# A change to a kernel

A Trainium2 kernel in raw Bass. Each change is traced through the code before it is run; then its result is given, and at the end why.

## The inputs

From the reference program:

~~~python
kernel_name = 'mk_gnn_ffn_d2_gnn_r16_1f9b7b'
~~~

The reference program's inputs, by name, type and shape:

~~~text
x: float32 [625, 768]
src: int32 [10000]
dst: int32 [10000]
edge_type_34: int32 [10000]
L0_gnn_W1: float32 [768, 768]
L0_gnn_a_src1: float32 [8, 96]
L0_gnn_a_dst1: float32 [8, 96]
L0_gnn_b1: float32 [768]
L0_gnn_W2: float32 [768, 768]
L0_gnn_a_src2: float32 [1, 768]
L0_gnn_a_dst2: float32 [1, 768]
L0_gnn_b2: float32 [768]
L0_ffn_router_w: float32 [8, 768]
L0_ffn_w1: float32 [8, 768, 192]
L0_ffn_b1: float32 [8, 192]
L0_ffn_w2: float32 [8, 192, 768]
L0_ffn_b2: float32 [8, 768]
L1_gnn_W_rel: float32 [34, 768, 768]
L1_gnn_W_root: float32 [768, 768]
L1_gnn_b_rgcn: float32 [768]
L1_gnn_W_gcn: float32 [768, 768]
L1_gnn_b_gcn: float32 [768]
L1_ffn_router_w: float32 [8, 768]
L1_ffn_probe_w: float32 [24, 768]
L1_ffn_router_emb: float32 [8, 24]
L1_ffn_fatigue: float32 [8]
L1_ffn_energy: float32 [8]
L1_ffn_w_fast1: float32 [8, 768, 192]
L1_ffn_w_slow1: float32 [8, 768, 192]
L1_ffn_h_fast1: float32 [8, 768, 192]
L1_ffn_m_gate1: float32 [8]
L1_ffn_b1: float32 [8, 192]
L1_ffn_w_fast2: float32 [8, 192, 768]
L1_ffn_w_slow2: float32 [8, 192, 768]
L1_ffn_h_fast2: float32 [8, 192, 768]
L1_ffn_m_gate2: float32 [8]
L1_ffn_b2: float32 [8, 768]
~~~

## The kernel

This version passes the check below. Parts that the changes do not touch are left out, as marked.

~~~python
import concourse.bass as bass
from concourse import mybir
import itertools
from contextlib import ExitStack, contextmanager
FP32, FP16, BF16, I32 = (mybir.dt.float32, mybir.dt.float16, mybir.dt.bfloat16, mybir.dt.int32)
ALU = mybir.AluOpType
ACT = mybir.ActivationFunctionType
AX = mybir.AxisListType
N, C = 625, 768
E_EDGES = 10000
P, NT = 125, 5
PP = P + 1
KC = C // 128
HC = C // 2
EP, EJ = 125, 80
REL = 34
W_SCALE = 64.0
T1 = REL + E_EDGES // 128
T1 += T1 % 2
UN = 4
# ... lines 21 to 27 left out
XW = 2 * HALF
# ... lines 29 to 33 left out
FH = F // 2
EARLY_CUTS = 4
FTILES = (2 * N + EXP * 127) // 128
class Tally:
    def __init__(self, sem):
        self.sem, self.base, self.n = sem, 0, 0
# ... lines 40 to 48 left out
        self.base, self.n = i * per + start, 0
        yield
        assert self.n == per, (self.n, per)
        self.base, self.n = 0, start + per * times
def chain(eng, tally):
    def link(ins):
        tally.up(ins)
        eng.wait_ge(tally.sem, tally.value())
# ... lines 57 to 75 left out
    def sb(self, name, shape, dt, ctx=None):
        return (ctx or self.ctx).enter_context(self.nc.sbuf_tensor(name, shape, dt))
    def pb(self, name, shape, dt=FP32, ctx=None):
        return (ctx or self.ctx).enter_context(self.nc.psum_tensor(name, shape, dt))
def edge_phase(K):
    nc, ins = K.nc, K.ins
    with ExitStack() as ctx:
        sb = lambda n, s, d: K.sb(n, s, d, ctx)
        edges_in = sb("edges_in", [EP, 3, EJ], I32)
        srcf, dstf, etf, key = (sb(n, [EP, EJ], FP32) for n in ("srcf", "dstf", "etf", "key"))
        record = K.table["record"]
        empty = sb("empty", [128, 4 * T1], FP32)
# ... lines 88 to 92 left out
        lane = K.table["lane"]
        tri = sb("tri", [EP, EP], FP32)
        ones = sb("ones", [EP, 128], FP32)
        GJ = REL * EJ
# ... lines 97 to 100 left out
        S = sb("S", [EP, 2, GJ], FP32)
# ... lines 102 to 104 left out
        before = sb("before", [EP, 2, REL], FP32)
        code, second, place, beside = (sb(n, [EP, EJ], FP32) for n in ("code", "second", "place", "beside"))
        codei, parti = (sb(n, [EP, EJ], I32) for n in ("codei", "parti"))
        rowi = K.table["rowi"]
# ... lines 109 to 113 left out
        relf = K.table["relf"]
        livef = sb("livef", [1, 3], FP32)
        firstf, tmp = (scratch[:, 2 * n * T1:2 * (n + 1) * T1].bitcast(FP32) for n in range(2))
# ... lines 117 to 123 left out
        with ExitStack() as pctx:
# ... lines 125 to 133 left out
            def _(eng):
                for a, name in ((1, "dst"), (0, "src"), (2, "edge_type_34")):
                    eng.dma_start(edges_in[:, a, :], ins[name].rearrange("(p j) -> p j", j=EJ)).then_inc(s["edges_loaded"], 16)
                eng.dma_start(K.x[:, :, :], ins["x"].rearrange("(i p) c -> p i c", p=P)).then_inc(s["x_loaded"], 16)
                eng.wait_ge(s["consts_ready"], 10)
                eng.dma_start(K.slot_dram.rearrange("(p a) b -> p (a b)", p=128), empty[:, :]).then_inc(s["emptied"], 16)
                nothing = empty[:, 0:HC].unsqueeze(1)
                eng.dma_start(K.acc_dram[0][N:N + 128, :].rearrange("p (h c) -> p h c", h=2), bc(nothing, [128, 2, HC])).then_inc(s["sums_zeroed"], 16)
# ... lines 142 to 148 left out
            def _(eng):
                ready = s["consts_ready"]
                eng.sem_inc(s["hots_free"], HOTS)
                eng.iota(iota_n[:, :], pattern=[[1, N]], base=0, channel_multiplier=0, allow_small_or_imprecise_dtypes=True).then_inc(ready, 1)
                eng.memset(zero16[:, :], 0.0).then_inc(ready, 1)
                eng.memset(zero[:, :], 0.0).then_inc(ready, 1)
                eng.iota(iota_g[:, :], pattern=[[1, REL]], base=0, channel_multiplier=0, allow_small_or_imprecise_dtypes=True).then_inc(ready, 1)
                eng.iota(iota_t[:, :], pattern=[[1, T1]], base=0, channel_multiplier=0, allow_small_or_imprecise_dtypes=True).then_inc(ready, 1)
                eng.iota(lane[:, :], pattern=[[0, 1]], base=N, channel_multiplier=1, allow_small_or_imprecise_dtypes=True).then_inc(ready, 1)
                eng.memset(empty[:, :], 0.0).then_inc(ready, 1)
# ... lines 159 to 163 left out
                eng.affine_select(out=tri[:, :], in_=tri[:, :], compare_op=ALU.is_gt, fill=0.0, base=0,
                                  pattern=[[1, EP]], channel_multiplier=-1).then_inc(ready, 1)
                eng.affine_select(out=K.ident[:, :], in_=K.ident[:, :], compare_op=ALU.not_equal, fill=1.0, base=0,
                                  pattern=[[1, 128]], channel_multiplier=-1).then_inc(ready, 1)
                eng.affine_select(out=K.below[:, :], in_=K.below[:, :], compare_op=ALU.is_gt, fill=0.0, base=0,
                                  pattern=[[-1, 128]], channel_multiplier=1).then_inc(ready, 1)
# ... lines 170 to 174 left out
            def _(eng):
# ... lines 176 to 204 left out
                link(eng.tensor_tensor(first[:, :], R[:, :], same[:, :], ALU.subtract))
                hots(15, 19)
                link(eng.tensor_tensor_scan(S[:, 0, :], first[:, :], zb, 0.0, ALU.add, ALU.add))
                hots(19, 23)
                link(eng.tensor_tensor_scan(S[:, 1, :], same[:, :], zb, 0.0, ALU.add, ALU.add))
                last = S[:, :, :].rearrange("p a (g j) -> p a g j", j=EJ)[:, :, :, EJ - 1]
                link(eng.tensor_copy(rowcnt[:, :, 0:1], last[:, :, 0:1]))
                eng.tensor_tensor(rowcnt[:, :, 1:REL], last[:, :, 1:REL], last[:, :, 0:REL - 1], ALU.subtract).then_inc(s["rowcnt_ready"], 1)
                hots(23, 28)
                link(eng.tensor_reduce(second[:, :], g2(same).rearrange("p g j -> p j g"), AX.X, ALU.add))
                hots(28, 31)
# ... lines 216 to 222 stand in the diff
                link(eng.tensor_scalar(d["nt"][:, :], d["nt"][:, :], 127.0, 128.0, ALU.add, ALU.max))
                link(eng.tensor_copy(nti[:, :], d["nt"][:, :]))
                link(eng.tensor_scalar(nti[:, :], nti[:, :], 7, None, ALU.logical_shift_right))
                link(eng.tensor_copy(d["tiles"][:, :], nti[:, :]))
                link(eng.tensor_tensor_scan(d["tin"][:, :], d["tiles"][:, :], bc(zero[:, :], [128, REL]), 0.0, ALU.add, ALU.add))
                link(eng.tensor_tensor(d["tex"][:, :], d["tin"][:, :], d["tiles"][:, :], ALU.subtract))
                link(eng.tensor_copy(before[:, :, :].rearrange("p a g -> p (a g)"), acc[0:EP, 7, 0:2 * REL]))
                link(eng.tensor_tensor(before[:, :, 1:REL], before[:, :, 1:REL], last[:, :, 0:REL - 1], ALU.subtract))
                link(eng.tensor_scalar(k[0:EP, :], d["tex"][0:EP, :], 128.0, 1.0, ALU.mult, ALU.subtract))
                link(eng.tensor_tensor(k[0:EP, :], k[0:EP, :], before[:, 0, :], ALU.add))
                link(eng.tensor_tensor(before[:, 1, :], before[:, 1, :], d["c"][0:EP, :], ALU.mult))
                link(eng.scalar_tensor_tensor(k[0:EP, :], k[0:EP, :], 512.0, before[:, 1, :], ALU.mult, ALU.add))
                link(eng.scalar_tensor_tensor(k[0:EP, :], d["fits"][0:EP, :], 256.0, k[0:EP, :], ALU.mult, ALU.add))
                hots(31, 35)
                over_g = lambda a: bc(a[0:EP, :].unsqueeze(2), [EP, REL, EJ])
                ranks = [S[:, a, :].rearrange("p (g j) -> p g j", j=EJ) for a in range(2)]
# ... lines 239 to 260 left out
                eng.tensor_tensor(rowi[:, :], place[:, :], beside[:, :], ALU.add).then_inc(s["ranks_ready"], 1)
# ... lines 262 to 301 left out
            def _(eng):
                def difference(j):
                    eng.activation(apart[:, j % 4, :], iota_n[:, :], ACT.Square, bias=minus_dst[:, j:j + 1]).then_inc(s["apart_ready"], 1)
                def hot(j):
                    eng.wait_ge(s["hots_free"], j + 1)
                    eng.wait_ge(s["apart_ready"], j + 1)
                    eng.activation(oh_d[:, j % HOTS, :], apart[:, j % 4, :], ACT.Relu, scale=-1.0, bias=ones[0:EP, 0:1]).then_inc(s["hots_d_ready"], 1)
# ... lines 309 to 320 left out
                for i in range(NT):
                    eng.wait_ge(s["transposed"], i + 1)
                    eng.copy(CT[:, i, :], acc[0:P, 2 * (i % 2):2 + 2 * (i % 2), :].rearrange("p b n -> p (b n)")[:, 0:N]).then_inc(s["ct_stored"], 1)
# ... lines 324 to 374 left out
def scatter_records(K, eng, done, first, end):
    for j in range(first, end):
# ... lines 377 to 383 stand in the diff
            last = eng.transpose(turned_ps[:, at:at + T1], K.table["tables"][:, a, :, b], K.ident[0:T1, 0:T1])
    return last
def slot_columns(K, eng, link, turned, turned_ps, ready):
    slots, none, tmp, relf, lane = (K.table[n] for n in ("slots", "none", "tmp", "relf", "lane"))
    link(eng.memset(K.slot_idx[:, T1:T1 + AHEAD, 0], 0))
    link(eng.memset(K.slot_idx[:, T1:T1 + AHEAD, 1], 2 * N))
    link(eng.memset(K.dst_col[:, T1:T1 + AHEAD, :], -1.0))
# ... lines 391 to 402 stand in the diff
    link(eng.tensor_copy(K.dst16[:, 0:T1], K.dst_col[:, 0:T1, 0]))
    link(eng.tensor_scalar(tmp[:, :], none[:, 0, :], lane[:, :], None, ALU.mult))
    link(eng.tensor_tensor(tmp[:, :], tmp[:, :], none[:, 0, :], ALU.add))
    link(eng.tensor_tensor(K.row_base[:, 0:T1], K.dst_col[:, 0:T1, 0], tmp[:, :], ALU.add))
    link(eng.tensor_scalar(K.row_move[:, 0:T1], K.row_base[:, 0:T1], -1.0, lane[:, :], ALU.mult, ALU.add))
    link(eng.tensor_scalar(tmp[:, :], K.dst_col[:, 0:T1, 0], 0.0, float(REL), ALU.max, ALU.mult))
    link(eng.tensor_tensor(tmp[:, :], tmp[:, :], relf[:, :], ALU.add))
    eng.tensor_copy(K.slot_pair[:, :], tmp[:, :]).then_inc(ready, 1)
def gather_inverse_counts(K, eng, done, start, end):
    for t in range(start, end):
        eng.indirect_dma_start(out=K.slot_inv[:, t:t + 1], out_offset=None, in_=K.qinv_dram,
                               in_offset=bass.IndirectOffsetOnAxis(ap=K.slot_pair[:, t:t + 1], axis=0)).then_inc(done, 16)
# ... lines 415 to 417 left out
        last = eng.bn_stats(K.stats[:, i, h, :], K.x[:, i, h * HC:(h + 1) * HC])
    return last
class Transposed:
    def __init__(self, K, name, src, xT, parts, psum, norm=None, halves=None):
        self.K, self.src, self.xT, self.parts, self.psum, self.norm, self.halves = K, src, xT, parts, psum, norm, halves
        self.s = {n: K.sem(name + "_" + n) for n in ("var_ready", "sd_ready", "rows_ready", "hi_ready", "lo_ready", "transposed", "copied_even", "copied_odd")}
# ... lines 424 to 438 left out
    def vector(self, eng, beside=None):
        K, s = self.K, self.s
        link = chain(eng, K.dve_chain)
# ... lines 442 to 454 left out
        def add_halves(i):
            loads, other = self.halves
            eng.wait_ge(loads[i], 64)
            eng.tensor_tensor(self.src[:, i, :], self.src[:, i, :], other[:, i, :], ALU.add).then_inc(s["rows_ready"], 1)
        def normalise(i):
            eng.tensor_scalar(self.src[:, i, :], K.x[:, i, :], self.mv[:, i, 0:1], self.sd[:, i:i + 1], ALU.subtract, ALU.mult
                              ).then_inc(s["rows_ready"], 1)
# ... lines 462 to 464 left out
        for i in range(NT):
# ... lines 466 to 468 left out
            eng.tensor_tensor(self.parts[:, i, 1, :], self.src[:, i, :], self.parts[:, i, 0, :], ALU.subtract).then_inc(s["lo_ready"], 1)
# ... lines 470 to 473 left out
    def scalar(self, eng, beside=None):
        K, s = self.K, self.s
# ... lines 476 to 478 left out
        for i in range(NT):
            if self.norm:
                eng.wait_ge(s["rows_ready"], i + 1)
            if self.halves:
                eng.wait_ge(s["rows_ready"], i + 1)
# ... lines 484 to 489 left out
    def tensor(self, eng, beside=None):
        K, s = self.K, self.s
# ... lines 492 to 507 left out
class Weights:
    def __init__(self, K, name, dram, stage, parts, group=2):
        self.K, self.dram, self.stage, self.parts = K, dram, stage, parts
# ... lines 511 to 519 left out
    def loaded(self, eng, k):
# ... lines 521 to 523 left out
    def scalar(self, eng, first=0, end=None):
# ... lines 525 to 527 left out
    def vector(self, eng, first=0, end=None):
        for k in range(first, end or self.chunks):
            eng.wait_ge(self.s_hi, k + 1)
            eng.scalar_tensor_tensor(self.parts[:, 1, k, :], self.stage[:, k, :], W_SCALE, self.parts[:, 0, k, :],
                                     ALU.mult, ALU.subtract).then_inc(self.s_lo, 1)
# ... lines 533 to 543 left out
def project_tiles(eng, psum, xT, W, waits, done, free=None, free_base=0):
# ... lines 545 to 558 left out
def gat_project(K, name, B, src, norm, w, a_src, a_dst, heads, ch, h_sb):
    nc = K.nc
    with ExitStack() as ctx:
        psum = K.pb(name + "_ps", [128, 8, 512], FP32, ctx)
        pT = [psum[:, 4 + 2 * b:6 + 2 * b, :].bitcast(FP16) for b in range(2)]
        pO = [psum[:, 2 * b:2 * b + 2, :] for b in range(2)]
        T = Transposed(K, name + "_t", src, B["xT"], B["parts"], pT, norm)
# ... lines 566 to 570 left out
        def _(eng):
            W.sync(eng)
            for n, a in enumerate((a_src, a_dst)):
# ... lines 574 to 581 stand in the diff
            for i in range(NT):
                last = eng.memset(h_sb[:, i, :, ch:ch + 1], 1.0)
            last.then_inc(s["ones_ready"], 1)
            eng.wait_ge(s["ones_ready"], 1)
            if heads > 1:
                scatter_records(K, eng, s["tabled"], TABLED_FIRST, EJ)
# ... lines 588 to 628 left out
def gat_attend(K, name, B, heads, ch, h_sb, finish):
    nc = K.nc
    J = heads * NT
    with ExitStack() as ctx:
# ... lines 633 to 635 left out
        row = lambda at: flat[0:P, at:at + N]
# ... lines 637 to 647 left out
        sums = [psum[0:P, 4 + b, 0:NT * (ch + 1)].rearrange("p (i c) -> p i c", c=ch + 1) for b in range(2)] if heads > 1 else None
# ... lines 649 to 721 left out
        def _(eng):
# ... lines 723 to 726 left out
            def weights(h):
                def make_t1(k):
                    eng.activation(t1[:, k % 2, :], row(u_at), ACT.Identity, bias=B["al_s"][:, h, k:k + 1]).then_inc(s["t1_ready"], 1)
# ... lines 730 to 761 left out
        def _(eng):
# ... lines 763 to 775 left out
            for h in range(heads):
# ... lines 777 to 779 left out
                if heads > 1 and h == 1:
                    turn_tables(K, eng, K.s_table_loaded, psum[:, 6, 0:4 * T1]).then_inc(s["table_turned"], 1)
# ... lines 782 to 816 left out
def gat_phase(K):
    nc, ins = K.nc, K.ins
    with ExitStack() as ctx:
        sb = lambda n, s, d: K.sb(n, s, d, ctx)
# ... lines 821 to 836 left out
        K.s_table_loaded = K.sem("table_loaded")
# ... lines 838 to 885 left out
def ffn_phase(K, layer):
# ... lines 887 to 890 left out
    NS = 2 * NT
    DOWNS, XS, YS = 5, 4, 5
    FLAT = F * C // 128
    CW = 2 * C
    with ExitStack() as ctx:
        sb = lambda n, s, d: K.sb("f%d_%s" % (layer, n), s, d, ctx)
# ... lines 897 to 930 left out
        lane = sb("lane", [P, 128], FP16)
# ... lines 932 to 934 left out
        values = sb("values", [P, NS, 3], FP16)
        chosen = sb("chosen", [P, 2, NT, EXP], FP32)
        rest = xT_raw[0:P, XS * 2 * C:].bitcast(FP32)
        past, ranks, over, before, slots, picked, reached = (
            rest[:, a:b] for a, b in itertools.pairwise(itertools.accumulate((FTILES * EXP, (NT + 1) * EXP, EXP * NT, EXP * EXP, NT * EXP, NS * EXP, NS * (FTILES + 1)), initial=0)))
        past, before, slots, ranks = (v.rearrange("p (i e) -> p i e", e=EXP) for v in (past[0:1, :], before, slots, ranks))
        over = over.rearrange("p (e i) -> p e i", i=NT)
# ... lines 942 to 945 left out
        base = sb("base", [P, EXP], FP32)
        slot = sb("slot", [P, NS], FP32)
        at_tile = sb("at_tile", [P, NS, FTILES], FP16)
        tile_no = sb("tile_no", [P, NS], FP32)
        place = sb("place", [P, NS], FP32)
        room = NS * 128 + NS * 3 * FTILES
        buf = K.graph[0:P, 0:2048].bitcast(FP16) if layer == 1 else sb("hots", [P, room], FP16)[:, :]
        hots = buf[:, 0:NS * 128].rearrange("p (n l) -> p n l", n=NS)
        weighted = buf[:, NS * 128:room].rearrange("p (n v t) -> p n v t", n=NS, v=3)
        number_row = sb("number_row", [1, FTILES], FP32)
# ... lines 956 to 961 stand in the diff
        mg2 = sb("mg2", [128, EXP], FP32) if layer == 0 else None
        b1 = sb("b1", [FH, EXP, 2], FP32) if layer == 0 else K.small["b1"]
# ... lines 964 to 969 left out
        pT = [psum[:, 4 + 2 * b:6 + 2 * b, :].bitcast(FP16) for b in range(2)]
        T = Transposed(K, "f%d_t" % layer, xn, xT, parts, pT, norm)
        s = {n: K.sem("f%d_%s" % (layer, n)) for n in (
# ... lines 973 to 983 stand in the diff
        pX = psum[:, 0:2, :].bitcast(FP16).rearrange("p b n -> p (b n)")[:, 0:2 * C]
        pU = [psum[0:FH, 2 + b, 0:256].rearrange("p (t n) -> p t n", t=2) for b in range(2)]
# ... lines 986 to 991 left out
        def _(eng):
# ... lines 993 to 1013 left out
            eng.dma_start(K.xn_dram.rearrange("(i p) c -> p i c", p=P), parts[:, :, :, :].rearrange("p i a c -> p i (a c)")).then_inc(s["stored"], 16)
            if layer == 1:
                eng.dma_start(K.out.rearrange("(i p) c -> p i c", p=P), K.x[:, :, :]).then_inc(s["seeded"], 16)
            if layer == 0:
# ... lines 1018 to 1024 left out
                for e in range(EXP):
                    eng.wait_ge(s["set_cut"], e + 1)
                    eng.dma_start(K.down_dram[e].rearrange("a (p n) -> p a n", p=128), halves).then_inc(s["set_stored"], 16)
                    if e + 2 < EXP:
# ... lines 1029 to 1044 stand in the diff
            loose = {"allow_small_or_imprecise_dtypes": True}
            if layer == 1:
                eng.memset(rw[NR - 1:NR, :], 1.0).then_inc(s["pool_ready"], 1)
                eng.wait_ge(s["pool_ready"], 1)
# ... lines 1049 to 1055 stand in the diff
            link(eng.memset(sooner[:, :], 1.0))
            eng.affine_select(out=sooner[:, :], in_=sooner[:, :], compare_op=ALU.is_gt, fill=0.0, base=0,
                              pattern=[[1, P]], channel_multiplier=-1).then_inc(s["pool_ready"], 1)
            link(eng.memset(ahead[:, :, :], 1.0))
            eng.affine_select(out=ahead[:, :, :], in_=ahead[:, :, :], compare_op=ALU.is_gt, fill=0.0, base=0,
                              pattern=[[1, EXP], [-1, EXP]], channel_multiplier=0).then_inc(s["pool_ready"], 1)
            def gather(t):
                if t >= XS:
                    eng.wait_ge(s["turned"], t - XS + 1)
                eng.indirect_dma_start(out=xs[:, t % XS, :], out_offset=None, in_=K.xn_dram,
                                       in_offset=bass.IndirectOffsetOnAxis(ap=token[:, t:t + 1], axis=0)).then_inc(gathered[t % XS], 16)
            def scatter(t):
                eng.wait_ge(s["y_ready"], t + 1)
                if layer == 0:
                    eng.indirect_dma_start(out=K.y_dram, out_offset=bass.IndirectOffsetOnAxis(ap=row[:, t:t + 1], axis=0),
                                           in_=y[:, t % YS, :], in_offset=None, bounds_check=2 * N - 1, oob_is_err=False
                                           ).then_inc(s_wrote[t % YS], 16)
# ... lines 1073 to 1083 stand in the diff
            eng.wait_ge(s["stored"], 16)
            eng.wait_ge(s["tokens_ready"], 1)
            for t in range(XS):
                gather(t)
            eng.wait_ge(s["rows_ready"], 1)
            for t in range(FTILES):
                if t + XS < FTILES:
                    gather(t + XS)
                scatter(t)
            eng.wait_ge(s["b2_placed"], 16 * EXP)
            if layer == 0:
                for i in range(NT):
# ... lines 1096 to 1102 stand in the diff
            link = chain(eng, K.dve_chain)
            def cut_down(e):
                eng.wait_ge(s["cut_hi"], e + 1)
                eng.scalar_tensor_tensor(w_down[0:FH, 1, e, :, :].rearrange("p t c -> p (t c)"), down_stage[:, e % DOWNS, :], W_SCALE,
                                         w_down[0:FH, 0, e, :, :].rearrange("p t c -> p (t c)"), ALU.mult, ALU.subtract).then_inc(s["cut_lo"], 1)
            def router_lo(i):
                if i == 2:
                    eng.wait_ge(s["rt_hi"], 1)
                    rps = psum[:, 0, 0:KC * NR].rearrange("p (k r) -> p k r", r=NR)
                    eng.scalar_tensor_tensor(rT[:, 1, :, :], rps, W_SCALE, rT[:, 0, :, :], ALU.mult, ALU.subtract).then_inc(s["rt_lo"], 1)
# ... lines 1113 to 1115 left out
            eng.scalar_tensor_tensor(b2p[:, 1, :], b2[:, :], W_SCALE, b2p[:, 0, :], ALU.mult, ALU.subtract).then_inc(s["b2_ready"], 1)
# ... lines 1117 to 1129 left out
            eng.wait_ge(s["pool_ready"], pool_ready)
# ... lines 1131 to 1163 left out
            eng.tensor_tensor(wk[:, :, 1], m8[:, :, 1], m8[:, :, 0], ALU.subtract).then_inc(s["diff_ready"], 1)
# ... lines 1165 to 1184 left out
            link(eng.tensor_tensor(reached[:, :, :], bc(slot[:, :].unsqueeze(2), [P, NS, FTILES + 1]), bc(steps[:, :].unsqueeze(1), [P, NS, FTILES + 1]), ALU.is_ge))
            eng.tensor_tensor(at_tile[:, :, :], reached[:, :, 0:FTILES], reached[:, :, 1:FTILES + 1], ALU.subtract)
            link(eng.tensor_reduce(tile_no[:, :], reached[:, :, :], AX.X, ALU.add))
            link(eng.scalar_tensor_tensor(place[:, :], tile_no[:, :], -128.0, slot[:, :], ALU.mult, ALU.add))
            for v in range(3):
                eng.tensor_tensor(weighted[:, :, v, :], at_tile[:, :, :], bc(values[:, :, v:v + 1], [P, NS, FTILES]), ALU.mult)
            for n in range(NS):
                last = eng.tensor_scalar(hots[:, n, :], lane[:, :], place[:, n:n + 1], None, ALU.is_equal)
            last.then_inc(s["hots_ready"], 1)
            link(eng.scalar_tensor_tensor(past[:, :, :], bc(steps[0:1, 0:FTILES].unsqueeze(2), [1, FTILES, EXP]), 1.0 / 128,
                                          bc(tiles[0:1, :].unsqueeze(1), [1, FTILES, EXP]), ALU.mult, ALU.is_ge))
            link(eng.tensor_reduce(number_row[:, :], past[:, :, :], AX.X, ALU.add))
# ... lines 1197 to 1210 stand in the diff
            if layer == 0:
                for e in range(EARLY_CUTS, EXP):
                    cut_down(e)
            def merge(e, part):
                w, slow, third = (sets[:, e % 2, a, :] for a in range(3))
                if part == 0:
# ... lines 1217 to 1219 left out
                else:
# ... lines 1221 to 1224 left out
                    eng.scalar_tensor_tensor(halves[:, 1, :], w, W_SCALE, halves[:, 0, :], ALU.mult, ALU.subtract).then_inc(s["set_cut"], 1)
            for t in range(FTILES):
                eng.wait_ge(s["h_hi"], t + 1)
                eng.tensor_tensor(hT[0:FH, t % 2, 1, :, :], h[:, t % 2, :, :], hT[0:FH, t % 2, 0, :, :], ALU.subtract).then_inc(s["h_lo"], 1)
                if layer == 0 and t < 2 * EXP:
                    merge(t // 2, t % 2)
            if layer == 0:
                for i in range(NT):
                    eng.wait_ge(s["choices_added"], i + 1)
                    eng.tensor_tensor(K.x[:, i, :], K.x[:, i, :], sums[:, i, 0, :], ALU.add).then_inc(s["x_added"], 1)
                    eng.wait_ge(s["x_added"], i + 1)
                    measure(K, eng, i)
        @block.scalar
        def _(eng):
# ... lines 1239 to 1247 left out
            def hidden(t):
                e = expert_of(eng, t)
                eng.wait_ge(s["up_ready"], t + 1)
                if t >= 2:
                    eng.wait_ge(s["down_ready"], t - 1)
                for c in range(2):
                    act = eng.activation(h[:, t % 2, c, :], pU[t % 2][:, c, :], ACT.Gelu if layer == 0 else ACT.Relu,
                                         bias=flat(b1[:, bass.ds(e, 1), c:c + 1]), scale=1.0 / W_SCALE)
# ... lines 1256 to 1259 left out
                    act = eng.activation(both, both, ACT.Square)
                act.then_inc(s["h_ready"], 1)
                eng.wait_ge(s["h_ready"], t + 1)
# ... lines 1263 to 1272 stand in the diff
                    eng.wait_ge(s["rt_ready"], 1)
                    rps = psum[:, 0, 0:KC * NR].rearrange("p (k r) -> p k r", r=NR)
                    eng.activation(rT[:, 0, :, :], rps, ACT.Copy, scale=W_SCALE).then_inc(s["rt_hi"], 1)
# ... lines 1276 to 1292 left out
            eng.wait_ge(s["pool_ready"], pool_ready)
# ... lines 1294 to 1302 left out
        def _(eng):
            def turn_router():
                eng.wait_ge(s["router_loaded"], 16 * (1 + layer))
                if layer == 1:
                    eng.wait_ge(s["pool_ready"], 1)
# ... lines 1308 to 1327 left out
            eng.wait_ge(s["pool_ready"], pool_ready)
# ... lines 1329 to 1358 left out
            def lower(t, e):
# ... lines 1360 to 1366 left out
                if t >= 2:
                    eng.wait_ge(s["y_ready"], t - 1)
                for c in range(2):
                    rows = slice(0, FH + c)
# ... lines 1371 to 1374 left out
                last.then_inc(s["down_ready"], 1)
# ... lines 1376 to 1391 left out
def project_block(K, name, src, norm, xT, parts, W, out, sync, vector, beside, gpsimd):
    with ExitStack() as ctx:
        psum = K.pb(name + "_ps", [128, 8, 512], FP32, ctx)
        pT = [psum[:, 4 + 2 * b:6 + 2 * b, :].bitcast(FP16) for b in range(2)]
# ... lines 1396 to 1433 left out
        self.K, self.stage = K, stage
# ... lines 1435 to 1466 left out
class Relation:
    def __init__(self, K, wstage, rows_a, rows_b, gcol):
        self.K, self.wstage, self.rows, self.gcol = K, wstage, (rows_a, rows_b), gcol
        self.s_staged = [K.sem("r_staged_%d" % u) for u in range(2)]
        self.s_col = K.sem("r_col_ready")
        self.s_gathered = [K.sem("r_gathered%d" % u) for u in range(UN)]
    def load_w(self, eng, r, u):
        w_rel = self.K.ins["L1_gnn_W_rel"]
        eng.dma_start(self.wstage[:, u, :, :], w_rel[r].rearrange("(k p) n -> p k n", p=128) if isinstance(r, int) else
                      w_rel[bass.ds(r, 1), :, :].rearrange("a (k p) n -> p (a k) n", p=128)).then_inc(self.s_staged[u], 16)
    def gather(self, eng, t, b):
        idx = self.K.slot_idx
        eng.tensor_copy(self.gcol[:, b, :], idx[:, t, :] if isinstance(t, int) else idx[:, bass.ds(t, 1), :].rearrange("p a b -> p (a b)")
                        ).then_inc(self.s_col, 1)
        eng.wait_ge(self.s_col, t + 1)
# ... lines 1482 to 1490 stand in the diff
    with ExitStack() as ctx:
        sb = lambda n, s, d: K.sb(n, s, d, ctx)
        rowsT = sb("r_rowsT", [128, 2, 2, KC, 128], FP16)
        S = sb("r_S", [128, 2, 2, 128], FP16)
        earlier = sb("r_earlier", [128, 128], FP16)
        dup = sb("r_dup", [128, 2], FP32)
        msg = sb("r_msg", [128, UN, C], FP32)
        scol = sb("r_scol", [128, UN], I32)
        pT = [K.pb("r_pT%d" % b, [128, 2, 512], FP32, ctx) for b in range(2)]
# ... lines 1500 to 1502 left out
        scattered = [K.sem("r_scattered%d" % a) for a in range(2)]
# ... lines 1504 to 1525 left out
        def _(eng):
            eng.dma_start(K.acc_dram[0][0:N, :].rearrange("(i p) c -> p i c", p=P), h1[:, :, :]).then_inc(s["seeded"], 16)
# ... lines 1528 to 1540 left out
            for a in range(2):
                eng.wait_ge(scattered[a], pairs * 16)
            load_sums(eng, 0, 2)
        @block.gpsimd
        def _(eng):
            def step(t, u, first):
                b = (u + AHEAD) % UN
                eng.wait_ge(s["meaned"], t + (AHEAD - UN + 1))
# ... lines 1549 to 1552 left out
                if not (first and u < 2):
                    eng.wait_ge(scattered[u % 2], (t - u % 2) * 8)
# ... lines 1555 to 1559 left out
                eng.indirect_dma_start(out=K.acc_dram[u % 2], out_offset=bass.IndirectOffsetOnAxis(ap=scol[:, u:u + 1], axis=0),
                                       in_=msg[:, u, :], in_offset=None, compute_op=ALU.add).then_inc(scattered[u % 2], 16)
# ... lines 1562 to 1568 left out
            for a in range(2):
                eng.wait_ge(scattered[a], pairs * 16)
# ... lines 1571 to 1574 left out
        def _(eng):
# ... lines 1576 to 1578 left out
            def hi(t, b, free):
# ... lines 1580 to 1585 left out
                eng.copy(out[:, 512:C], pT[b][:, 1, 0:C - 512]).then_inc(s["hi_ready"], 1)
            def step(t, u, first):
# ... lines 1588 to 1599 left out
                if not first:
                    eng.wait_ge(scattered[u % 2], (t - u % 2) * 8 - 16)
# ... lines 1602 to 1609 left out
        def _(eng):
# ... lines 1611 to 1616 left out
            def lo(t, b):
# ... lines 1618 to 1620 left out
                eng.tensor_tensor(lo_[:, 512:C], pT[b][:, 1, 0:C - 512], hi_[:, 512:C], ALU.subtract).then_inc(s["copied"], 1)
            def select(t, u, free):
# ... lines 1623 to 1625 left out
                row = pT[b][:, 1, 256:384]
                eng.tensor_scalar(S[:, b, 0, :], row, entry(K.dst_col, t, 0), None, ALU.is_equal)
                eng.tensor_scalar(S[:, b, 1, :], row, entry(K.dst_col, t, 1), None, ALU.is_equal).then_inc(s["select_ready"], 1)
# ... lines 1629 to 1634 left out
                if free:
                    eng.wait_ge(scattered[u % 2], (t - u % 2) * 8 - 16)
# ... lines 1637 to 1650 left out
            for u in range(UN):
                step(u, u, True)
                add_gcn_bias(eng, range(u, NT if u == UN - 1 else u + 1))
            live_turns(eng, step)
        @block.tensor
        def _(eng):
            def spread(t, b):
                eng.matmul(pT[b][:, 1, 256:384], bc(col(K.dst16, t), [128, 128]), K.ident16[:, :], start=True, stop=True).then_inc(s["spread"], 1)
            def mean(t, b, turn):
                eng.wait_ge(gathered[b], turn)
                eng.nop(nofuse=True)
# ... lines 1662 to 1673 stand in the diff
            mean(0, 0, 32)
            def step(t, u, first):
                b = (u + 1) % UN
                turn = 32 * (1 + (u + 1) // UN) if first else (t - u) * (32 // UN) + 32 * (1 + (u + 1) // UN)
# ... lines 1678 to 1696 left out
def gcn_phase(K, h1, halves, load_sums, xT, parts, W, z, dinv, merged):
    with ExitStack() as ctx:
        psum = K.pb("n_ps", [128, 8, 512], FP32, ctx)
        pT = [psum[:, 4 + 2 * b:6 + 2 * b, :].bitcast(FP16) for b in range(2)]
# ... lines 1701 to 1766 left out
def rgcn_phase(K):
    nc, ins = K.nc, K.ins
    with ExitStack() as ctx:
        sb = lambda n, s, d: K.sb("q_" + n, s, d, ctx)
        rows = sb("parts", [128, 2 * KC * XW + NT * 2 * C], FP16)
# ... lines 1772 to 1781 left out
        def store_rows(eng, T, s):
            eng.dma_start(bias[:, :], ins["L1_gnn_b_rgcn"].partition_broadcast(P)).then_inc(s["biases_loaded"], 16)
            eng.wait_ge(T.s["lo_ready"], NT)
            eng.dma_start(K.xn_dram.rearrange("(i p) c -> p i c", p=P), parts[:, :, :, :].rearrange("p i a c -> p i (a c)")).then_inc(s["extra"], 16)
# ... lines 1786 to 1791 left out
        def first_gathers(eng, T, s):
            eng.wait_ge(T.s["lo_ready"], NT)
            eng.memset(rows_b[:, :, :], 0.0).then_inc(s["zeroed"], 1)
# ... lines 1795 to 1812 left out
        def load_sums(eng, first, end):
            for i in range(first, end):
                for a, part in enumerate((h1, xn)):
                    for p, q in ((0, 112), (112, P)):
# ... lines 1817 to 1823 stand in the diff
            relation_phase(K, wstage, wring, relation, h1, w_gcn, merged, load_sums, add_gcn_bias, small_loaded)
        w_gcn.parts = sb("gcn_parts", [128, 2, KC, C], FP16)
        gcn_phase(K, h1, (loads, xn), load_sums, xT, parts, w_gcn, xn, dinv, merged)
_OUTS = [((N, C), "float32")]
# ... lines 1828 to 1834 left out
def build(nc, ins, out):
    with ExitStack() as ctx:
        K = Core(nc, ctx, ins, out)
        K.x = K.sb("x", [P, NT, C], FP32)
        K.stats = K.sb("stats", [P, NT, 2, 6], FP32)
        K.ident = K.sb("ident", [128, 128], FP32)
        K.ident16 = K.sb("ident16", [128, 128], FP16)
        K.below = K.sb("below", [128, 128], FP16)
        K.graph = K.sb("graph", [128, 3 * NT * N + 1], BF16)
        K.counts = K.graph[0:P, 0:2 * NT * N].bitcast(FP32).rearrange("p (i n) -> p i n", n=N)
        K.maskT = K.graph[0:P, 2 * NT * N:3 * NT * N].rearrange("p (i n) -> p i n", n=N)
        K.deg = K.sb("deg", [P, NT], FP32)
        K.slot_idx = K.sb("slot_idx", [128, T1 + AHEAD, 2], I32)
        K.dst_col = K.sb("dst_col", [128, T1 + AHEAD, 2], FP32)
        K.dst16 = K.sb("dst16", [128, T1 + AHEAD], FP16)
        K.row_base = K.sb("row_base", [128, T1 + AHEAD], FP32)
        K.row_move = K.sb("row_move", [128, T1 + AHEAD], FP32)
        K.slot_inv = K.sb("slot_inv", [128, T1], FP32)
        K.slot_pair = K.sb("slot_pair", [128, T1], I32)
        K.rel_row = K.sb("rel_row", [1, T1], I32)
        K.live_row = K.sb("live_row", [1, 3], I32)
        K.first_row = K.sb("first_row", [1, T1], I32)
        K.slot_dram = nc.dram_tensor("slot_dram", (2 * T1 * 128, 2), FP32).ap()
        K.qinv_dram = nc.dram_tensor("qinv_dram", (REL * N, 1), FP32).ap()
        K.acc_dram = [nc.dram_tensor("acc_dram%d" % a, (6 * 128, C), FP32).ap() for a in range(2)]
        K.xn_dram = nc.dram_tensor("xn_dram", (N, 2 * C), FP16).ap()
        K.y_dram = nc.dram_tensor("y_dram", (2 * N, C), FP32).ap()
        K.down_dram = nc.dram_tensor("down_dram", (EXP, 2, F * C), FP16).ap()
        with ExitStack() as first:
# ... lines 1864 to 1870 stand in the diff
                gat_phase(K)
                K.end_phase()
# ... lines 1873 to 1901 left out
~~~

## The check

Each version is built for the chip and then run in the instruction-level simulator with its race detector on. The run must end, and the outputs must be finite and agree with the reference within bounds. A version can fail by a data race, a semaphore race, a deadlock, NaN or inf, wrong values, a read of memory that it has not written, or a refusal by the build. The simulator fills memory that was never written with NaN and refuses most reads of bytes that still belong to an earlier tile.

## Change 1, to the kernel above

~~~diff
--- before.py
+++ after.py
@@ -216,7 +216,7 @@
                 eng.wait_ge(s["prefix_ready"], 1)
                 total = acc[:, 7, 128:128 + 2 * REL].rearrange("p (a g) -> p a g", a=2)
                 k = d["k"]
-                link(eng.tensor_scalar(d["fits"][:, :], total[:, 1, :], 128.0, None, ALU.is_le))
+                link(eng.tensor_scalar(d["fits"][:, :], total[:, 1, :], 64.0, None, ALU.is_le))
                 link(eng.tensor_scalar(d["c"][:, :], d["fits"][:, :], -511.0, 512.0, ALU.mult, ALU.add))
                 link(eng.scalar_tensor_tensor(d["nt"][:, :], d["fits"][:, :], 1.0, total[:, 1, :], ALU.is_lt, ALU.mult))
                 link(eng.tensor_tensor(d["nt"][:, :], d["nt"][:, :], total[:, 0, :], ALU.add))
@@ -377,7 +377,7 @@
         eng.indirect_dma_start(out=K.slot_dram, out_offset=bass.IndirectOffsetOnAxis(ap=K.table["rowi"][:, j:j + 1], axis=0),
                                in_=K.table["record"][:, j, :], in_offset=None).then_inc(done, 16)
 def turn_tables(K, eng, loaded, turned_ps):
-    eng.wait_ge(loaded, 16)
+    eng.wait_ge(loaded, 48)
     for a in range(2):
         for b in range(2):
             at = (a * 2 + b) * T1
@@ -391,12 +391,13 @@
     link(eng.memset(K.dst16[:, T1:T1 + AHEAD], -1.0))
     link(eng.memset(K.row_base[:, T1:T1 + AHEAD], 0.0))
     link(eng.memset(K.row_move[:, T1:T1 + AHEAD], 0.0))
+    link(eng.tensor_scalar(K.table["part"][:, :], lane[:, :], float(N + 64), -2.0, ALU.is_ge, ALU.add))
     eng.wait_ge(turned, 1)
     link(eng.tensor_copy(slots[:, :, :, :].rearrange("p a b t -> p (a b t)"), turned_ps))
     link(eng.tensor_scalar(none[:, :, :], slots[:, :, 0, :], 0.0, None, ALU.is_equal))
     link(eng.tensor_scalar(K.slot_idx[:, 0:T1, 0], slots[:, 0, 0, :], 1.0, 0.0, ALU.subtract, ALU.max))
     link(eng.scalar_tensor_tensor(tmp[:, :], none[:, 1, :], 2.0 * N, slots[:, 1, 0, :], ALU.mult, ALU.add))
-    link(eng.tensor_scalar(K.slot_idx[:, 0:T1, 1], tmp[:, :], 1.0, None, ALU.subtract))
+    link(eng.tensor_scalar(K.slot_idx[:, 0:T1, 1], tmp[:, :], 2.0, K.table["part"][:, :], ALU.mult, ALU.add))
     link(eng.tensor_scalar(K.dst_col[:, 0:T1, 0], slots[:, 0, 1, :], 1.0, None, ALU.subtract))
     link(eng.scalar_tensor_tensor(tmp[:, :], none[:, 1, :], -1.0, slots[:, 1, 1, :], ALU.mult, ALU.add))
     link(eng.tensor_scalar(K.dst_col[:, 0:T1, 1], tmp[:, :], 1.0, None, ALU.subtract))
@@ -574,8 +575,10 @@
                 eng.dma_start(a_bc[:, n, :], a.rearrange("h c -> (h c)").partition_broadcast(P)).then_inc(s["a_loaded"], 16)
             if heads > 1:
                 eng.wait_ge(s["tabled"], 16 * (EJ - TABLED_FIRST))
-                eng.dma_start(K.table["tables"][:, :, :, :].rearrange("t a l b -> t a (l b)"),
-                              K.slot_dram.rearrange("(a t l) b -> t a (l b)", a=2, l=128)).then_inc(K.s_table_loaded, 16)
+                records = K.slot_dram.rearrange("(a t l) b -> a t l b", a=2, l=128)
+                eng.dma_start(K.table["tables"][:, 0, :, :], records[0]).then_inc(K.s_table_loaded, 16)
+                for half in range(2):
+                    eng.dma_start(K.table["tables"][:, 1, half * 64:(half + 1) * 64, :], records[1, :, 0:64, :]).then_inc(K.s_table_loaded, 16)
             eng.wait_ge(s["a_loaded"], 32)
         @block.gpsimd
         def _(eng):
@@ -956,6 +959,7 @@
         exp_row = sb("exp_row", [1, FTILES], I32)
         token = sb("token", [128, FTILES], I32)
         row = sb("row", [128, FTILES], I32)
+        second_row = sb("second_row", [128, FTILES], I32)
         empty = sb("empty", [128, FTILES], FP32)
         second = sb("second", [128, FTILES], FP32)
         gate = sb("gate", [128, FTILES], FP32)
@@ -973,11 +977,12 @@
             "router_loaded", "small_loaded", "pool_ready", "rt_ready", "rt_hi", "rt_lo", "logits_ready", "diff_ready", "exp_ready", "norm_ready",
             "root_ready", "members_ready", "ranked", "hots_ready", "tabled", "experts_ready", "tokens_ready", "rows_ready", "gates_ready",
             "b2_ready", "b2_placed", "stored", "seeded", "down_loaded", "cut_hi", "cut_lo", "set_merged", "set_cut", "set_stored", "turned", "evicted", "up_ready", "relu_ready", "h_ready", "h_hi", "h_lo",
-            "down_ready", "y_ready", "scattered", "choices_added", "x_added")}
+            "down_ready", "y_ready", "choices_added", "x_added", "out_added")}
         s_down = [K.sem("f%d_down_chunk%d" % (layer, c)) for c in range(DOWNS)]
         gathered = [K.sem("f%d_gathered%d" % (layer, u)) for u in range(XS)]
         s_set = [K.sem("f%d_set%d" % (layer, u)) for u in range(2)]
         summed = [K.sem("f%d_summed%d" % (layer, i)) for i in range(NT)]
+        stores = 32 if layer else 16
         s_wrote = [K.sem("f%d_wrote%d" % (layer, u)) for u in range(YS)]
         if layer == 0:
             sums = K.up[:, :, :, :, :].rearrange("q a k e f -> q (a k e f)")[0:P, 0:4 * NT * C].bitcast(FP32).rearrange("p (i a c) -> p i a c", i=NT, a=2)
@@ -1029,16 +1034,14 @@
                         load_set(e + 2)
                 eng.wait_ge(s["set_stored"], 16 * EXP)
             eng.wait_ge(s["stored"], 16)
+            for u in range(YS):
+                eng.wait_ge(s_wrote[u], stores * len(range(u, FTILES, YS)))
             if layer == 0:
-                for u in range(YS):
-                    eng.wait_ge(s_wrote[u], 16 * len(range(u, FTILES, YS)))
                 eng.wait_ge(s["up_ready"], FTILES)
                 both = K.y_dram.rearrange("(a n) c -> n a c", a=2)
                 for i in range(NT):
                     for p, q in ((0, 112), (112, P)):
                         eng.dma_start(sums[p:q, i, :, :], both[i * P + p:i * P + q, :, :]).then_inc(summed[i], 16)
-            else:
-                eng.wait_ge(s["scattered"], 16 * FTILES)
         @block.gpsimd
         def _(eng):
             link = chain(eng, K.pool_chain)
@@ -1049,7 +1052,7 @@
             eng.iota(iota8[:, :], pattern=[[1, EXP]], base=0, channel_multiplier=0, **loose).then_inc(s["pool_ready"], 1)
             eng.iota(steps[:, :], pattern=[[128, FTILES + 1]], base=0, channel_multiplier=0, **loose).then_inc(s["pool_ready"], 1)
             eng.iota(lane[:, :], pattern=[[1, 128]], base=-128, channel_multiplier=0, **loose).then_inc(s["pool_ready"], 1)
-            eng.iota(values[:, :, 0].rearrange("p (a i) -> p a i", a=2), pattern=[[0 if layer else N, 2], [P, NT]], base=1, channel_multiplier=1, **loose).then_inc(s["pool_ready"], 1)
+            eng.iota(values[:, :, 0].rearrange("p (a i) -> p a i", a=2), pattern=[[N, 2], [P, NT]], base=1, channel_multiplier=1, **loose).then_inc(s["pool_ready"], 1)
             eng.memset(hT[:, :, 0, :, :], 1.0).then_inc(s["pool_ready"], 1)
             eng.memset(hT[:, :, 1, :, :], 0.0).then_inc(s["pool_ready"], 1)
             eng.memset(every[:, :], 1.0).then_inc(s["pool_ready"], 1)
@@ -1073,11 +1076,12 @@
                     return
                 if t == 0:
                     eng.wait_ge(s["seeded"], 16)
-                else:
-                    eng.wait_ge(s["scattered"], 16 * t)
                 eng.indirect_dma_start(out=K.out, out_offset=bass.IndirectOffsetOnAxis(ap=row[:, t:t + 1], axis=0),
                                        in_=y[:, t % YS, :], in_offset=None, bounds_check=N - 1, oob_is_err=False, compute_op=ALU.add
-                                       ).then_inc(s["scattered"], 16)
+                                       ).then_inc(s_wrote[t % YS], 16)
+                eng.indirect_dma_start(out=K.y_dram, out_offset=bass.IndirectOffsetOnAxis(ap=second_row[:, t:t + 1], axis=0),
+                                       in_=y[:, t % YS, :], in_offset=None, bounds_check=N - 1, oob_is_err=False
+                                       ).then_inc(s_wrote[t % YS], 16)
             eng.wait_ge(s["b2_ready"], 1)
             for e in range(EXP):
                 eng.dma_start(w_down[FH:FH + 1, :, e, 1, :], b2p[e:e + 1, :, :]).then_inc(s["b2_placed"], 16)
@@ -1096,7 +1100,12 @@
                     eng.wait_ge(summed[i], 32)
                     eng.tensor_tensor(sums[:, i, 0, :], sums[:, i, 0, :], sums[:, i, 1, :], ALU.add).then_inc(s["choices_added"], 1)
             else:
-                eng.wait_ge(s["scattered"], 16 * FTILES)
+                for u in range(YS):
+                    eng.wait_ge(s_wrote[u], stores * len(range(u, FTILES, YS)))
+                for i in range(NT):
+                    rows = slice(i * P, (i + 1) * P)
+                    eng.dma_start(K.out[rows, :], K.y_dram[rows, :], accum_op=ALU.add).then_inc(s["out_added"], 16)
+                eng.wait_ge(s["out_added"], 16 * NT)
         pool_ready = 9 + layer
         @block.vector
         def _(eng):
@@ -1197,14 +1206,16 @@
             eng.tensor_scalar(exp_row[:, :], number_row[:, :], EXP - 1.0, None, ALU.min).then_inc(s["experts_ready"], 1)
             eng.wait_ge(s["tabled"], 1)
             table = psum[:, 6, 0:3 * FTILES].rearrange("p (v t) -> p v t", v=3)
-            if layer == 0:
-                link(eng.tensor_scalar(second[:, :], table[:, 0, :], N + 1.0, -float(N), ALU.is_ge, ALU.mult))
-                link(eng.scalar_tensor_tensor(second[:, :], table[:, 0, :], -1.0, second[:, :], ALU.add, ALU.add))
-                eng.tensor_scalar(token[:, :], second[:, :], 0.0, None, ALU.max).then_inc(s["tokens_ready"], 1)
-            else:
-                eng.tensor_scalar(token[:, :], table[:, 0, :], -1.0, 0.0, ALU.add, ALU.max).then_inc(s["tokens_ready"], 1)
+            link(eng.tensor_scalar(second[:, :], table[:, 0, :], N + 1.0, -float(N), ALU.is_ge, ALU.mult))
+            link(eng.scalar_tensor_tensor(second[:, :], table[:, 0, :], -1.0, second[:, :], ALU.add, ALU.add))
+            eng.tensor_scalar(token[:, :], second[:, :], 0.0, None, ALU.max).then_inc(s["tokens_ready"], 1)
             link(eng.tensor_scalar(empty[:, :], table[:, 0, :], 0.0, 4.0 * N, ALU.is_equal, ALU.mult))
-            eng.scalar_tensor_tensor(row[:, :], table[:, 0, :], -1.0, empty[:, :], ALU.add, ALU.add).then_inc(s["rows_ready"], 1)
+            last = eng.scalar_tensor_tensor(row[:, :], table[:, 0, :], -1.0, empty[:, :], ALU.add, ALU.add)
+            if layer == 1:
+                link(last)
+                link(eng.tensor_scalar(empty[:, :], table[:, 0, :], N + 1.0, 2.0 * N, ALU.is_lt, ALU.mult))
+                last = eng.tensor_tensor(second_row[:, :], second[:, :], empty[:, :], ALU.add)
+            last.then_inc(s["rows_ready"], 1)
             link(eng.tensor_copy(gate[:, :], table[:, 1, :]))
             link(eng.tensor_tensor(gate[:, :], gate[:, :], table[:, 2, :], ALU.add))
             eng.tensor_scalar(gate[:, :], gate[:, :], 1.0 / W_SCALE, None, ALU.mult).then_inc(s["gates_ready"], 1)
@@ -1263,10 +1274,8 @@
                 eng.activation(hT[0:FH, t % 2, 0, :, :].rearrange("p c n -> p (c n)"), both, ACT.Copy).then_inc(s["h_hi"], 1)
             def weigh(t):
                 eng.wait_ge(s["down_ready"], t + 1)
-                if t >= YS and layer == 0:
-                    eng.wait_ge(s_wrote[t % YS], 16 * (t // YS))
-                elif t >= YS:
-                    eng.wait_ge(s["scattered"], 16 * (t - YS + 1))
+                if t >= YS:
+                    eng.wait_ge(s_wrote[t % YS], stores * (t // YS))
                 eng.activation(y[:, t % YS, :].rearrange("p (b n) -> p b n", b=2), pY[t % 2], ACT.Copy, scale=gate[:, t:t + 1]).then_inc(s["y_ready"], 1)
             def router_hi(i):
                 if i == 2:
@@ -1482,9 +1491,9 @@
         eng.nop(nofuse=True)
         eng.indirect_dma_start(out=self.rows[0][:, b, :], out_offset=None, in_=self.K.xn_dram,
                                in_offset=bass.IndirectOffsetOnAxis(ap=self.gcol[:, b, 0:1], axis=0)).then_inc(self.s_gathered[b], 16)
-        eng.indirect_dma_start(out=self.rows[1][:, b, :], out_offset=None, in_=self.K.xn_dram,
+        eng.indirect_dma_start(out=self.rows[1][:, b, :], out_offset=None, in_=self.K.xn_dram.rearrange("n (a c) -> (n a) c", a=2),
                                in_offset=bass.IndirectOffsetOnAxis(ap=self.gcol[:, b, 1:2], axis=0),
-                               bounds_check=N - 1, oob_is_err=False).then_inc(self.s_gathered[b], 16)
+                               bounds_check=2 * N - 1, oob_is_err=False).then_inc(self.s_gathered[b], 16)
 def relation_phase(K, wstage, wring, relation, h1, w_gcn, merged, load_sums, add_gcn_bias, small_loaded):
     nc, ins = K.nc, K.ins
     rows, gathered = relation.rows, relation.s_gathered
@@ -1662,12 +1671,10 @@
                 eng.wait_ge(s["select_ready"], t + 1)
                 eng.nop(nofuse=True)
                 for k in range(KC):
-                    n = 0
-                    for side in range(2):
-                        for a in range(2):
-                            last = eng.matmul(pT[b % 2][:, k // 4, (k % 4) * 128:(k % 4 + 1) * 128], rows[side][:, b, a * C + k * 128:a * C + (k + 1) * 128],
-                                              S[:, b % 2, side, :], start=n == 0, stop=n == 3)
-                            n += 1
+                    out = pT[b % 2][:, k // 4, (k % 4) * 128:(k % 4 + 1) * 128]
+                    for a in range(2):
+                        eng.matmul(out, rows[0][:, b, a * C + k * 128:a * C + (k + 1) * 128], S[:, b % 2, 0, :], start=a == 0, stop=False)
+                    last = eng.matmul(out, rows[1][:, b, k * 128:(k + 1) * 128], S[:, b % 2, 1, :], start=False, stop=True)
                 last.then_inc(s["meaned"], 1)
             spread(0, 0)
             spread(1, 1)
@@ -1817,7 +1824,7 @@
                         eng.dma_start(part[p:q, i, :], K.acc_dram[a][i * P + p:i * P + q, :]).then_inc(loads[i], 16)
         merged = MergedFirst(K, wstage[:, :, :, :].rearrange("p s k n -> p s (k n)").rearrange("p s (a n) -> p s a n", a=3))
         with ExitStack() as relation_ctx:
-            rows_b = K.sb("q_rows_b", [128, UN, 2 * C], FP16, relation_ctx)
+            rows_b = K.sb("q_rows_b", [128, UN, C], FP16, relation_ctx)
             relation = Relation(K, wstage, rows_a, rows_b, K.sb("q_gcol", [128, UN, 2], I32, relation_ctx))
             project_block(K, "q1", xn, norm, xT, parts, w_root, h1, store_rows, add_bias, beside=w_first, gpsimd=first_gathers)
             w_gcn = Weights(K, "q2_w", rows_view(ins["L1_gnn_W_gcn"]), wstage[:, 0], None)
@@ -1864,7 +1871,7 @@
             K.up = K.sb("up", [128, 2, KC, EXP, F], FP16, first)
             with ExitStack() as early:
                 K.table = {n: K.sb("table_" + n, shape, dt, early) for n, shape, dt in (
-                    ("record", [EP, EJ, 2], FP32), ("rowi", [EP, EJ], I32), ("relf", [128, T1], FP32), ("lane", [128, 1], FP32),
+                    ("record", [EP, EJ, 2], FP32), ("rowi", [EP, EJ], I32), ("relf", [128, T1], FP32), ("lane", [128, 1], FP32), ("part", [128, 1], FP32),
                     ("tables", [T1, 2, 128, 2], FP32), ("slots", [128, 2, 2, T1], FP32), ("none", [128, 2, T1], FP32), ("tmp", [128, T1], FP32))}
                 edge_phase(K)
                 K.end_phase()
~~~

### Trace

1. Hunks in order.
   - `fits` threshold goes from 128 to 64.
   - `turn_tables` waits for 48 instead of 16.
   - `slot_columns` gains `part` and a new `slot_idx[...,1]` formula.
   - The table load becomes three DMAs, the second table loaded twice from its lines 0..63.
   - `second_row` [128, FTILES] I32 is added.
   - Semaphore `scattered` goes, `out_added` comes; `stores` is 32 in layer 1 and 16 in layer 0.
   - Sync's tail waits, the `values` iota, `scatter`, the gpsimd tail, the token and row arithmetic, and `weigh` change.
   - The second gather reads `xn_dram` as 2N rows of C; `mean` drops from 4 to 3 matmuls per k.
   - `rows_b` halves; `table["part"]` is added.

2. Table load. `tables[:, 0, :, :]` takes [T1,128,2] from `records[0]`. `tables[:, 1, half*64:(half+1)*64, :]` takes [T1,64,2] from `records[1, :, 0:64, :]`. With T1 = 34+78 = 112 the partitions fit. The three destinations are disjoint and cover the tile. Each DMA adds 16, and `eng.wait_ge(loaded, 48)` is the full sum, so no partial count can meet it. The source is ordered by the wait on `tabled`.

3. Can a second record sit at line 64 or above and be dropped? `fits` now means at most 64 seconds in a relation. `c` is 512-511=1 when it fits and 512 otherwise, and `nt` adds the seconds to the first table when it does not. So relations with 65..128 seconds move theirs to the main table. The final place arithmetic (lines 239 to 260) is left out, so whether ranks become lines 0..63 cannot be read. The old limit of 128 with 128 lines implies the same relation as 64 with 64 lines. The tile bound still holds: each relation uses at most one tile beyond its floor of edges/128, so the sum is at most 112.

4. Do duplicates in the main table give right sums? `S[:, b, 0, :]` compares a slot's spread destination with every slot's `dst_col`, so equal destinations in one tile are summed. `row_move` is lane minus row_base, with lane = N+p, a means of sending duplicates to a trash row; 625+127 = 752 lies below 768. The fallback exists in the kernel; how `dup` uses it is left out.

5. `part`: lane is N+p, so `is_ge` N+64 then add -2 gives -2 for p<64 and -1 for p>=64. It is written on the vector engine through `link`, which waits, before the read as an fp32 [128,1] scalar. That is legal: the Trainium skill's VectorE page allows a per-partition [P,1] operand. For a present second, `slots[:,1,0]` is row+1, so the index is 2·row or 2·row+1. For an absent one tmp = 1250, giving 2498 or 2499, beyond `bounds_check=2 * N - 1` = 1249. The ahead entries hold 2N = 1250, also beyond it.

6. Gather and mean. `xn_dram` row n holds hi then lo, as stored from `parts` with `(a c)`. The view `(n a) c` makes row 2n hi and 2n+1 lo. Partitions 0..63 therefore hold hi and 64..127 lo of the same records. `dst_col[:, t, 1]` is duplicated the same way because both table halves are equal, so one matmul over 128 partitions adds hi and lo. An absent entry has dst_col -2, while the spread row is -1 or at least 0, so its S is 0. `rows_b` is zeroed by `eng.memset(rows_b[:, :, :], 0.0)`, so skipped rows are finite; later stale ones are finite as well.

7. Accumulation: per k, a=0 has start, a=1 neither flag, rows[1] stop. Groups of a bank run one after another, so a later start clears bits only of finished sums. The spread at columns 256:384 of bank 1 is a finished single matmul; its data stays. `last` is the third matmul of k=5, and MATMULs complete in order per the TensorE page. Gather counts stay two per tile, 32, matching `turn`.

8. FFN indices, layer 1. `values` runs 1..1250, exact in FP16. Cases:
   - v=1: second = 0, token 0, row 0, second_row 0+1250, skipped.
   - v=625: row 624; 625 < 626, so second_row is 1874, skipped.
   - v=626: second = 625-625 = 0, row 625 is beyond N-1, second_row 0.
   - v=1250: token 624, row 1249 skipped, second_row 624.
   - v=0: second -1, token 0, row 2499, second_row 1249, beyond 624.

   So `K.out` gets each first choice once and `y_dram[0:N]` each second choice once; all N rows read later are written.

9. Vector chain: `link(last)` orders the `row` instruction's read of `empty` before its overwrite. `second` was linked earlier. The final `last` alone carries `rows_ready`; gpsimd waits for it before scattering, so `second_row` is complete.

10. Scatters. Are accumulating scatters of different t racing, now that `scattered` is gone? Firsts have unique rows, so no two touch the same bytes of `K.out`; the lost-update hazard on the DMA page needs the same bytes. `seeded` is waited at t=0, and later scatters follow that wait on the same issuer. `y_dram` reuse: layer 0's loads into `sums` are consumed through `summed` waits long before.

11. Slot reuse: `weigh(t)` for t=YS=5 waits s_wrote[0] >= 32, both DMAs of t=0 in full. t=10 waits 64. The next increments on that slot follow `y_ready`, hence this wait, so fills from another use cannot leak. In layer 0 it is 16·(t//YS), as before. The tails wait stores·len(range(u, FTILES, YS)), which is exact.

12. Final add: `eng.dma_start(K.out[rows, :], K.y_dram[rows, :], accum_op=ALU.add)` on gpsimd follows all s_wrote waits, so both operands have landed. Five DMAs cover disjoint 125-row blocks; 16·5 is the full count. The DMA page ties accumulate to SWDGE, which this is. DRAM to DRAM is not excluded there; the keyword's spelling rests on the builder, which the printed code does not show elsewhere.

13. Leftovers: printed uses of `s["scattered"]` in ffn are all removed; relation_phase's `scattered` is a local list. SBUF growth is one small I32 row per ffn and 4 bytes for `part`, while `rows_b` shrinks.

14. Weighing: no fault was found. The riskiest new access is the DRAM-to-DRAM accumulate into `K.out`, closed by `eng.wait_ge(s_wrote[u], stores * len(range(u, FTILES, YS)))`. The remaining doubt is the unseen rank-to-line code behind the 64 limit, which would show as wrong values. The forecast is a pass.

Verdict before the run: it passes the check (chance of passing: 79 in 100).

### Result

The version was refused by the build.

~~~text
AssertionError: dma_start(accum_op=add): each DMA descriptor would accumulate 6000 source elements, over the DGE compute engine's limit of 2048 (NEURON_ISA_TPB_DMA_MAX_CCE_ELEMENT); on TRN2 such a descriptor aborts, hangs or returns wrong sums. Pass max_dma_last_dim=8192 (bytes) or smaller to split the rows.
  line 1889, in build: ffn1_phase(K)
  line 1400, in ffn1_phase: ffn_phase(K, 1)
  line 1045, in ffn_phase: @block.gpsimd
  line 1107, in _: eng.dma_start(K.out[rows, :], K.y_dram[rows, :], accum_op=ALU.add).then_inc(s["out_added"], 16)
~~~

## Trying a fix

The build refuses the accumulating `dma_start` in the gpsimd tail of layer 1, a line that change 1 added: one descriptor would take 6000 source elements, and the limit is 2048. `K.out[rows, :]` and `K.y_dram[rows, :]` are each 125 whole rows of C = 768, hence one contiguous run of 96000 elements. 96000 / 16 = 6000, so the run was likely cut only into sixteen equal pieces. Step 12 of the trace checked engine, order and count, but not the size of a descriptor. A repair has to bound the piece and keep the add and its semaphore count. A bound of one row, 4 * C = 3072 bytes, is under the message's 8192 and divides the run evenly. The printed indirect accumulates move rows of 768 elements, and need no change.

~~~diff
--- before.py
+++ after.py
@@ -1105,5 +1105,5 @@
                 for i in range(NT):
                     rows = slice(i * P, (i + 1) * P)
-                    eng.dma_start(K.out[rows, :], K.y_dram[rows, :], accum_op=ALU.add).then_inc(s["out_added"], 16)
+                    eng.dma_start(K.out[rows, :], K.y_dram[rows, :], accum_op=ALU.add, max_dma_last_dim=4 * C).then_inc(s["out_added"], 16)
                 eng.wait_ge(s["out_added"], 16 * NT)
         pool_ready = 9 + layer
~~~

With a bound of 3072 bytes no descriptor carries more than 768 fp32 elements, under 2048, whichever way the run is cut. Each DMA still adds 16 once, so the wait for 16 * NT holds, and the five row blocks stay disjoint. No space is added. What remains is what the refusal hid: the race detector's view of the accumulating scatters now in flight together, and the left-out place arithmetic behind the 64-line second table. Chance of passing: 80 in 100.

The patched version passed the check.

The pass confirms that the bound removes the refusal, and that the 64-line second table and the accumulating scatters in flight together, the doubts of the forecast, do not fail the check; the patched version was not run on a chip. The patch cures the fault: the same rows are added under the same waits, in smaller descriptors. It gives up no part of the change and no overlap. No other printed place needs the bound.

## Why change 1 failed

The deciding rule is the compute unit's limit on one accumulating descriptor. The Trainium skill's DMA page gives it too: CCE takes at most 2048 elements on trn2. Before the change the second choices reached `K.out` only through indirect scatters from `y[:, t % YS, :]`, one row per index, so no long contiguous run was accumulated. The build refuses the failing version, so no program of it reaches a chip.

The trace in hindsight. Step 12 failed. It checked order, the count of 16·5 and the SWDGE rule, then wrote "DRAM to DRAM is not excluded there" and left its doubt at the keyword's spelling. It never counted the descriptor size, as if an accumulating DMA might move a run of any length.

The printed shapes were enough for suspicion: both sides are blocks of whole rows, hence contiguous, and the DMA page describes how software can split such a run over 16 engines.

Step 14 did name this DMA as the riskiest access, but closed it with `eng.wait_ge(s_wrote[u], stores * len(range(u, FTILES, YS)))`, a line about ordering that says nothing of size. Its remaining doubt, the rank-to-line code behind the 64 limit, did not show as wrong values in the patched version. The index cases of step 8 and the slot counts of step 11 hold.

To carry over. When a change adds an accumulating DMA, count the elements that each descriptor would carry, after any contiguous rows merge and the run is split over the engines, and compare with the compute unit's 2048 on trn2, besides checking its waits and issuing engine.
